# A change to a kernel

A Trainium2 kernel in raw Bass. Each change is traced through the code before it is run; then its result is given, and at the end why.

## The inputs

From the reference program:

~~~python
kernel_name = 'mk_decoder_postln_d1_seqx_r4_871be3'
~~~

The reference program's inputs, by name, type and shape:

~~~text
x: float32 [4, 1024, 256]
ctx_1024: float32 [4, 154, 256]
L0_attn_Wq: float32 [16, 256, 64]
L0_attn_Wk: float32 [16, 256, 64]
L0_attn_Wv: float32 [16, 256, 64]
L0_attn_Wp: float32 [1024, 256]
L0_attn_bp: float32 [256]
L0_xattn_conv_w: float32 [4, 256, 256]
L0_xattn_conv_b: float32 [256]
L0_ffn_Wg: float32 [256, 8]
L0_ffn_W1: float32 [8, 256, 1024]
L0_ffn_W2: float32 [8, 1024, 256]
~~~

## The kernel

This version passes the check below. Parts that the changes do not touch are left out, as marked.

~~~python
import concourse.bass as bass
from concourse import mybir
from contextlib import ExitStack
F32 = mybir.dt.float32
F32R = mybir.dt.float32r
ACT = mybir.ActivationFunctionType
ALU = mybir.AluOpType
AX = mybir.AxisListType
P = 128
BANK = 512
HILO = 2
RING = 8
# ... lines 13 to 16 left out
def build_constants(nc, ctx):
    ident = ctx.enter_context(nc.sbuf_tensor("ident", [P, P], F32))
    ones = ctx.enter_context(nc.sbuf_tensor("ones", [P, P], F32R))
    ident_zeroed = ctx.enter_context(nc.semaphore("ident_zeroed"))
    ident_ready = ctx.enter_context(nc.semaphore("ident_ready"))
    return ident, ident_zeroed, ident_ready, ones
class Route:
# ... lines 24 to 29 left out
    def __init__(self, nc, ctx, x, bp, ctx_in, conv_w, conv_b, Wg, Wp, oT_dram, xe_dram, const):
        B, N, D = x.shape
        self.B, self.N, self.D = B, N, D
        self.x, self.bp, self.ctx_in, self.conv_w, self.conv_b, self.Wg = x, bp, ctx_in, conv_w, conv_b, Wg
        self.oT_dram, self.xe_dram = oT_dram, xe_dram
        self.ident, _, _, ones = const
        self.ones = ones[:, :].bitcast(F32)
        self.CC = CC = oT_dram.shape[1]
        self.wp_rows = Wp.rearrange("(e c h) n -> h e c n", h=2, c=CC)
        self.S = S = ctx_in.shape[1]
        self.RATE = RATE = conv_w.shape[0]
        self.TB = TB = N // P
# ... lines 42 to 53 left out
        def sb(name, shape, dt=F32):
            return ctx.enter_context(nc.sbuf_tensor(name, shape, dt))
        def sem(name):
            return ctx.enter_context(nc.semaphore(name))
# ... lines 58 to 71 left out
        self.before = sb("before", [P, P])
# ... lines 73 to 116 left out
        self.xb_done = sem("xb_done")
# ... lines 118 to 120 left out
        self.o_lo_done = sem("o_lo_done")
        self.y_ready = sem("y1_ready")
        self.z_done = sem("z1_done")
# ... lines 124 to 157 left out
    LEAD = 2
# ... lines 159 to 217 left out
    def split_place(self, T):
        t = T - self.TB * (self.B - 1)
        if t > self.LEAD:
            return self.splits[0][:, T % self.SPLITS], self.splits[1][:, T % self.SPLITS], self.SPLITS
        if t == self.LEAD:
            return self.o_hi[:, :, :], self.o_lo[:, :, :], self.LEAD + 1
# ... lines 224 to 243 left out
    def load_o(self, sp, T):
# ... lines 245 to 250 left out
        sp.dma_start(buf, self.oT_dram[b, :, :, t * P:(t + 1) * P].rearrange("c p n -> p c n")).then_inc(loaded, 16)
    def load_pair(self, sp, t):
        pair = (t - self.KEPT) // 2
        sp.dma_start(self.o_pairs[pair], self.oT_dram[self.B - 1, :, :, t * P:(t + 2) * P].rearrange("c p n -> p c n")
# ... lines 255 to 266 left out
        TB, HT, TC, SM = self.TB, self.HT, self.TC, self.SM
# ... lines 268 to 332 left out
    def set_consts(self, pool):
        EX, B, CAP = self.EX, self.B, self.CAP
# ... lines 335 to 366 left out
    def send(self, pool, b, t, sent):
# ... lines 368 to 371 left out
        pool.indirect_dma_start(
            out=self.xe_dram[:, :], out_offset=bass.IndirectOffsetOnAxis(ap=self.send_to[:, T:T + 1], axis=0),
# ... lines 374 to 428 left out
        TB, EX = self.TB, self.EX
# ... lines 430 to 494 left out
        self.steps += 1
        ins.then_inc(self.dve_step, 1)
        dve.wait_ge(self.dve_step, self.steps)
    def spread(self, a):
        return a[:, :].rearrange("p (t a) -> p t a", a=1).broadcast_to([P, self.TB, self.EX])
    def over_tokens(self, a):
        return a[:, :].rearrange("p (a e) -> p a e", a=1).broadcast_to([P, self.TB, self.EX])
    def choose(self, dve, b):
        dve.wait_ge(self.logits_out, self.TB // 2 * (b + 1))
        dve.wait_ge(self.consts_set, self.CONSTS)
        work = self.work[:, :, :]
        self.step(dve, dve.tensor_reduce(self.top[:, :], self.logits[:, :, :], AX.X, ALU.max))
        dve.tensor_tensor(self.shifted_logits[:, :, :], self.logits[:, :, :], self.spread(self.top), ALU.subtract
                          ).then_inc(self.shifted, 1)
        dve.wait_ge(self.shifted, b + 1)
        self.step(dve, dve.scalar_tensor_tensor(out=work, in0=self.shifted_logits[:, :, :], scalar=0.0,
                                                in1=self.over_tokens(self.rank), op0=ALU.is_ge, op1=ALU.mult))
        self.step(dve, dve.tensor_reduce(self.first[:, :], work, AX.X, ALU.max))
        self.step(dve, dve.tensor_tensor(self.mask, self.over_tokens(self.rank), self.spread(self.first), ALU.is_equal))
    def find_gate(self, dve, b):
        dve.wait_ge(self.exp_done, b + 1)
        self.step(dve, dve.tensor_reduce(self.top[:, :], self.gates[:, :, :], AX.X, ALU.add))
        dve.reciprocal(self.gate[:, :], self.top[:, :])
    def count_masks(self, dve, b):
        dve.tensor_reduce(self.tiles_before[:, :, :], self.masks_before, AX.X, ALU.add).then_inc(self.mask_done, 1)
    def find_kept(self, dve, b, bank):
        CAP, EX, TB = float(self.CAP), self.EX, self.TB
        base = self.base[:, b, :]
        in_tile = bank[:, 0:TB * EX].rearrange("p (t e) -> p t e", t=TB)
        total = bank[:, TB * EX:(TB + 1) * EX]
        dve.wait_ge(self.count_ready, b + 1)
        dve.tensor_scalar(self.dropped[:, :, :], in_tile, -CAP, 0.0, ALU.add, ALU.max)
        dve.tensor_tensor(self.number[:, :, :], in_tile,
                          base.rearrange("p (a e) -> p a e", a=1).broadcast_to([P, TB, EX]), ALU.add)
        dve.scalar_tensor_tensor(out=self.kept[:, :, :], in0=in_tile, scalar=CAP, in1=self.mask,
                                 op0=ALU.is_lt, op1=ALU.mult)
        dve.tensor_scalar(self.taken[:, :], total, CAP, -CAP, ALU.min, ALU.add)
        dve.scalar_tensor_tensor(out=self.free_row[:, :], in0=total, scalar=CAP, in1=base, op0=ALU.min, op1=ALU.add
                                 ).then_inc(self.counts_out, 1)
    def find_numbers(self, dve, b):
        EX = self.EX
        dve.wait_ge(self.counts_out, b + 1)
        dve.tensor_reduce(self.dropped_before[:, :], self.dropped[:, :, :], AX.X, ALU.add)
        dve.tensor_reduce(self.keep[:, :], self.kept[:, :, :], AX.X, ALU.add)
        self.step(dve, dve.tensor_tensor(self.work[:, :, :], self.number[:, :, :], self.kept[:, :, :], ALU.mult))
        dve.tensor_reduce(self.row[:, :], self.work[:, :, :], AX.X, ALU.add)
    def find_free(self, dve, b):
        EX = self.EX
        dve.tensor_tensor(self.x2[:, :, self.GATE:self.GATE + 1], self.gate[:, :].rearrange("p (t a) -> p t a", a=1),
                          self.keep[:, :].rearrange("p (t a) -> p t a", a=1), ALU.mult)
        self.step(dve, dve.tensor_tensor(self.triangle[:, :, :], self.lower[:, :, :],
                                         self.taken[:, :].rearrange("p (a f) -> p a f", a=1).broadcast_to([P, EX, EX]),
                                         ALU.mult))
        self.step(dve, dve.tensor_reduce(self.free_before[:, :], self.triangle[:, :, :], AX.X, ALU.add))
    def find_place(self, dve, b):
        number, inside, work = self.number[:, :, :], self.inside[:, :, :], self.work[:, :, :]
        self.step(dve, dve.tensor_tensor(number, self.spread(self.dropped_before), self.over_tokens(self.free_before),
                                         ALU.add))
        dve.tensor_tensor(inside, number, self.over_tokens(self.taken), ALU.add)
        self.step(dve, dve.tensor_tensor(work, number, self.over_tokens(self.free_row), ALU.add))
        self.step(dve, dve.scalar_tensor_tensor(out=work, in0=inside, scalar=0.0, in1=work, op0=ALU.is_lt, op1=ALU.mult))
        self.step(dve, dve.scalar_tensor_tensor(out=work, in0=number, scalar=0.0, in1=work, op0=ALU.is_ge, op1=ALU.mult))
        self.step(dve, dve.tensor_reduce(self.place[:, :], work, AX.X, ALU.add))
    def find_rows(self, dve, b):
        tiles = slice(b * self.TB, (b + 1) * self.TB)
        self.step(dve, dve.scalar_tensor_tensor(out=self.place[:, :], in0=self.keep[:, :], scalar=0.0,
                                                in1=self.place[:, :], op0=ALU.is_equal, op1=ALU.mult))
        self.step(dve, dve.tensor_tensor(self.row[:, :], self.row[:, :], self.place[:, :], ALU.add))
        dve.tensor_copy(self.send_to[:, tiles], self.row[:, :]).then_inc(self.rows_ready, 1)
FIRST_BITES = ([("q", 0, 0), ("k", 0, 0), ("k", 0, 1), ("q", 0, 1)] + [("v", 0, m) for m in range(4)] + [("q", 1, 0)])
STEPS = tuple(tuple(line.split()) for line in (
    "early av av av pass score score pass sum av recip pass score score pass late bite bite",
    "bite norm score pass early av pass score score pass score pass late av av av",
    "av pass score score pass early av sum pass score score pass bite late av recip av",
    "pass norm score score pass early bite bite av pass score score pass late av av av"))
def bites_of(g, quarter, pairs):
    t, m = g // 2 + 1, 2 * (g % 2)
# ... lines 572 to 578 stand in the diff
    TILES = N // P
    PAIRS = B * H // 2
    PER_BATCH = H // 2
    UNITS = 2 * PAIRS
    HALVES = 2 * UNITS
    KT = N // P
    KH = KT // 2
    JT = BANK // P
    PASSES = 2 * JT
    SCALE = E ** -0.5
    T_PAIRS = TILES // 2
    GROUPS = B * T_PAIRS
    STAGED = 2 * T_PAIRS
    EARLY = 7
    IN_AV = STAGED + 5
    LATER = {(0, "pass", 0): (("x^T", 8),), (0, "score", 0): (("pass", 1, 2),), (0, "pass", 1): (("x^T", 9), ("x^T", 10)),
             (0, "pass", 2): (("x^T", 11),), (0, "score", 2): (("pass", 1, 3),), (0, "pass", 3): (("x^T", 12),),
             (1, "norm", 0): (("x^T", 13),), (1, "pass", 0): (("x^T", 14),), (1, "pass", 1): (("x^T", 15),)}
    PLACES = ("early", "late")
    BLOCK = 32
    SHARED = UNITS - 2
    LAST_TILES = TILES * (B - 1)
    assert 2 * E == P and KT == 8 and SCALE == 0.125 and N == 2 * BANK
    ident, ident_zeroed, ident_ready, one_rows = const
    ones = one_rows[:, :].bitcast(F32)
    BITES = list(FIRST_BITES)
    START_OF, END_OF = {}, {}
    for g in range(PAIRS):
        for quarter in range(4):
            START_OF[4 * g + quarter] = len(BITES)
            BITES += bites_of(g, quarter, PAIRS)
            END_OF[4 * g + quarter] = len(BITES)
    NUMBER = {bite: n for n, bite in enumerate(BITES)}
    def last_bite(b):
        return max(NUMBER["q", PER_BATCH * (b + 1) - 1, 1], NUMBER["k", PER_BATCH * (b + 1) - 1, 1],
                   NUMBER["v", PER_BATCH // 2 * (b + 1) - 1, 3])
    def lows_to(n):
        return sum(kind != "v" for kind, _, _ in BITES[:max(n + 1, 0)])
    def first_steps():
        found = [("x^T", 0), ("x^T", 1), ("bite", 0), ("bite", 1)]
        between = iter([(("x^T", 2),), (("x^T", 3),)] + [(("bite", n),) for n in range(2, 7)]
                       + [(("x^T", 4), ("x^T", 5)), (("x^T", 6), ("x^T", 7))])
        for u, i in [(0, i) for i in (0, 2, 4, 6, 1, 3, 5, 7)] + [(1, 0), (1, 1)]:
            found.append(("pass", u, i))
            found += next(between, ())
        return found + [("bite", n) for n in range(7, len(FIRST_BITES))]
    def route_steps(h):
        b, s = divmod(h, HALVES // B)
        if b > 0:
            early, late = route.plan(b - 1, s)
            if b > 1 and s < route.OVER:
                before = route.plan(b - 2, s + HALVES // B)
                early, late = before[0] + early, before[1] + late
            return early, late
        return {6: [("wp", 0)], 7: [("wp", 1)], 8: [("consts",)]}.get(s, []), []
    def steps_of(h):
        u, second = divmod(h, 2)
        seen = dict.fromkeys(STEPS[h % 4], 0)
        for name in STEPS[h % 4]:
            i = seen[name]
            seen[name] += 1
            kt = KH * second + i
            if name == "score" and h < HALVES:
                yield "score", u, kt
            if name == "pass" and u + 1 + second < UNITS:
                yield "pass", u + 1 + second, PASSES // 2 * (1 - second) + i
            if name == "bite":
                if h < HALVES and START_OF[h] + i < END_OF[h]:
                    yield "bite", START_OF[h] + i
            if name in PLACES and h < HALVES:
                yield from route_steps(h)[PLACES.index(name)]
            if name == "av" and 0 < h <= HALVES:
                yield "av", (h - 1) // 2, KH * (1 - second) + i
            if h == HALVES and name == "sum":
                yield "split", LAST_TILES
            if u > 0 and name == "sum":
                yield "sum", u - 1
            if u > 0 and name == "recip":
                yield "recip", u - 1
            if u > 0 and name == "norm":
                yield "norm", u - 1
            yield from LATER.get((h, name, i), ())
    def all_steps():
        yield from first_steps()
        for h in range(HALVES + 2):
            yield from steps_of(h)
        for t in range(1, route.LEAD + 1):
            yield "split", LAST_TILES + t
        for t in range(route.LEAD):
            yield "proj", LAST_TILES + t
    SPARE = {}
    for step in all_steps():
        if step[0] == "x^T" and step[1] >= IN_AV or step[0] == "bite" and step[1] >= EARLY or step[0] in ("sum", "proj", "old", "comp", "x2T", "logits", "count"):
            SPARE[step] = sum(len(banks) for banks in SPARE.values()) % 3,
        if step[0] == "pass":
            first = sum(len(banks) for banks in SPARE.values())
            SPARE[step] = first % 3, (first + 1) % 3
    PASS_NO = {step: n for n, step in enumerate(step for step in SPARE if step[0] == "pass")}
    with ExitStack() as ctx:
# ... lines 678 to 684 stand in the diff
        w_lo = sb("w_lo", [P, 2, 2, KC, P], F32R)
        wv_raw = sb("wv_raw", [P, KC, 4 * E])
        wv_hi = sb("wv_hi", [P, KC, 4 * E], F32R)
        wv_lo = sb("wv_lo", [P, KC, 4 * E], F32R)
        q_hi = sb("q_hi", [P, 2, N], F32R)
        q_lo = sb("q_lo", [P, 2, N], F32R)
        k_hi = sb("k_hi", [P, 2, N], F32R)
        k_lo = sb("k_lo", [P, 2, N], F32R)
        prob_sum = sb("prob_sum", [P, 2, 2, BANK])
        sums = sb("sums", [P, BANK])
        inverse = sb("inverse", [P, BANK // BLOCK])
        o_out = sb("o_out", [P, 2, BANK])
        max_of = sb("max_of", [P, 2, 2, JT, 2])
        neg_max = sb("neg_max", [P, BLOCK], F32R)
        neg_rows = sb("neg_rows", [P, BLOCK], F32R)
        shift_rows = sb("shift_rows", [P, 2, BANK], F32R)
        score_ps = [ctx.enter_context(nc.psum_tensor(f"score_ps{i}", [P, 2, BANK], F32)) for i in range(2)]
        av_ps = ctx.enter_context(nc.psum_tensor("av_ps", [P, BANK], F32))
        spare_ps = [ctx.enter_context(nc.psum_tensor(f"spare_ps{i}", [P, BANK], F32)) for i in range(3)]
        route.lead_splits = [[part[:, 0].rearrange("p (c n) -> p c n", n=P) for part in pair]
                             for pair in ((q_hi, q_lo), (k_hi, k_lo))]
        x_tok = [probs[:, 2 * b:2 + 2 * b, :, :].rearrange("p r h q -> p (r h q)")
                 .rearrange("p (t d) -> p t d", d=D) for b in range(B)]
        xT = [xT_kept[:, b % 2] for b in range(B)]
        aside = [a[:, :, :].rearrange("p c d -> p (c d)").rearrange("p (k n) -> p k n", k=KC)
                 for a in (route.wp_hi, route.wp_lo, route.x1)]
        aside.append(route.o_in[:, :, :, :].rearrange("p a c n -> p (a c n)").rearrange("p (k n) -> p k n", k=KC))
        xT_place = [(xT[b][:, 0], xT[b][:, 1]) for b in range(2)]
        xT_place += [(aside[0], aside[1]), (aside[2].bitcast(F32R), aside[3].bitcast(F32R))]
        x_in = [sem(f"x_in{b}") for b in range(B)]
        x_half_in = sem("x_half_in")
        x_transposed = sem("x_transposed")
        xT_high_done = sem("xT_high_done")
        xT_low_done = sem("xT_low_done")
        xT_stored = sem("xT_stored")
        xT_loaded = [sem(f"xT_loaded{i}") for i in range(2)]
        rows_zeroed = sem("rows_zeroed")
        rows_set = sem("rows_set")
        w_loaded = sem("w_loaded")
        w_split_hi = sem("w_split_hi")
        w_split = sem("w_split")
        wv_loaded = sem("wv_loaded")
        wv_split_hi = sem("wv_split_hi")
        wv_split = sem("wv_split")
        bite_ready = sem("bite_ready")
        bite_hi_done = sem("bite_hi_done")
        bite_lo_done = sem("bite_lo_done")
        pass_ready = sem("pass_ready")
        pass_read = sem("pass_read")
        max_done = sem("max_done")
        max_zeroed = sem("max_zeroed")
        max_found = sem("max_found")
        shift_in = [sem(f"shift_in{i}") for i in range(2)]
        score_ready = sem("score_ready")
        probs_ready = sem("probs_ready")
        prob_added = sem("prob_added")
        prob_added_here = sem("prob_added_here")
        av_ready = sem("av_ready")
        sum_ready = sem("sum_ready")
        sum_turned = sem("sum_turned")
        recip_done = sem("recip_done")
# ... lines 746 to 752 stand in the diff
            if n < STAGED:
                bank = score_ps[n % 2][:, 0, :]
            elif n < IN_AV:
                bank = av_ps[:, :]
            else:
                bank = spare(("x^T", n))[0][:, :]
            return bank.rearrange("p (k n) -> p k n", k=KC)
        def bite_bank(n):
            return score_ps[n % 2][:, 1, :] if n < EARLY else spare(("bite", n))[0]
        @block.sync
        def _(sp):
            def load_w(p):
                wait(sp, w_split, p)
                head = 2 * (p % PER_BATCH)
                for i, w in enumerate((Wq, Wk)):
                    for k in range(KC):
                        sp.dma_start(w_raw[:, i, k, :].rearrange("p (h e) -> p h e", h=2),
                                     w[head:head + 2, k * P:(k + 1) * P, :].rearrange("h d e -> d h e")
                                     ).then_inc(w_loaded, 16)
            def load_wv(t):
                wait(sp, wv_split, t)
                head = 4 * (t % (PER_BATCH // 2))
                for k in range(KC):
                    sp.dma_start(wv_raw[:, k, :].rearrange("p (h e) -> p h e", h=4),
                                 Wv[head:head + 4, k * P:(k + 1) * P, :].rearrange("h d e -> d h e")
                                 ).then_inc(wv_loaded, 16)
            def move_shift(u):
                sp.wait_ge(max_done, u + 1)
                wait(sp, score_ready, KT * (u - 1))
                for r in range(P // BLOCK):
                    rows = neg_rows[r * BLOCK:r * BLOCK + 2 * JT, :]
                    heads = shift_rows[0:E + 1:E, u % 2, :].rearrange("h (j r i) -> h r j i", j=JT, i=BLOCK)
                    sp.dma_start(heads[:, r].bitcast(F32), rows.bitcast(F32)).then_inc(shift_in[u % 2], 16)
            def store_o(u):
                sp.wait_ge(o_done, u + 1)
                b, hp, c = u // (2 * PER_BATCH), u // 2 % PER_BATCH, u % 2
                sp.dma_start(oT_dram[b, hp, :, c * BANK:(c + 1) * BANK], o_out[:, u % 2, :]
                             ).then_inc(o_stored[u % 2], 16)
            def load_x(b, tiles, done):
                sp.dma_start(x_tok[b][:, tiles], x[b].rearrange("(t p) d -> p t d", p=P)[:, tiles]).then_inc(done, 16)
            def wait_o(T):
                b, t = divmod(T, TILES)
                if t == 0:
                    for i in range(2):
                        sp.wait_ge(o_stored[i], 16 * PER_BATCH * (b + 1))
            def store_xT(b):
                sp.wait_ge(xT_low_done, T_PAIRS * (b + 1))
                for part in range(HILO):
                    sp.dma_start(xT_dram[b - 2, :, part], xT_place[b][part].bitcast(F32)).then_inc(xT_stored, 16)
            def load_xT(b):
                sp.wait_ge(xT_stored, 16 * HILO * 2)
                sp.wait_ge(bite_ready, last_bite(b - 2) + 1)
                for part in range(HILO):
                    sp.dma_start(xT[b][:, part].bitcast(F32), xT_dram[b - 2, :, part]).then_inc(xT_loaded[b - 2], 16)
            load_x(0, slice(0, TILES // 2), x_half_in)
            load_w(0)
            load_x(0, slice(TILES // 2, TILES), x_in[0])
            load_wv(0)
            load_x(1, slice(0, TILES), x_in[1])
            load_x(2, slice(0, TILES), x_in[2])
            load_x(3, slice(0, TILES), x_in[3])
            load_w(1)
            load_wv(1)
            load_w(2)
            sp.wait_ge(rows_set, 2)
            move_shift(0)
            for h in range(HALVES):
                u, second = divmod(h, 2)
                g, quarter = divmod(h, 4)
                for name, *at in route_steps(h)[0]:
                    if name == "load_x":
                        route.load_x(sp, *at)
                    if name == "load_o":
                        wait_o(at[0])
                        route.load_o(sp, *at)
                    if name == "load_cw":
                        route.load_cw(sp, *at)
# ... lines 830 to 854 left out
                if h == HALVES - 5:
                    sp.wait_ge(av_ready, KT * (UNITS - 4))
                    weights.load(sp, 0, 0)
# ... lines 858 to 867 left out
        @block.gpsimd
        def _(pool):
# ... lines 870 to 886 left out
            def add(u, kt):
# ... lines 888 to 892 left out
                if kt == 1:
                    wait(pool, sum_ready, u - 1)
                    pool.tensor_tensor(out, probs[:, (n - 1) % RING, heads], probs[:, n % RING, heads], ALU.add
                                       ).then_inc(prob_added, 1)
                else:
                    pool.wait_ge(prob_added, done)
                    pool.tensor_tensor(out, out, probs[:, n % RING, heads], ALU.add).then_inc(prob_added, 1)
# ... lines 900 to 941 left out
        @block.tensor
        def _(pe):
# ... lines 944 to 1015 left out
            def weigh(u, kt):
# ... lines 1017 to 1025 left out
                for hd in range(2):
                    last = pe.matmul(av_ps[hd * E:(hd + 1) * E, :], v[:, quad % 2, kt, 2 * first_head + hd, :],
                                     probs[:, n % RING, hd, :], start=(kt == 0), stop=(kt == KT - 1))
# ... lines 1029 to 1091 left out
        @block.scalar
        def _(act):
# ... lines 1094 to 1105 left out
            def exp(u, kt):
# ... lines 1107 to 1115 left out
                act.activation(probs[:, n % RING], score_ps[n % 2][:, :, :], ACT.Exp).then_inc(probs_ready, 1)
# ... lines 1117 to 1144 left out
        @block.vector
        def _(dve):
# ... lines 1147 to 1176 left out
            def add_here(u, kt):
# ... lines 1178 to 1180 left out
                if kt == 1:
                    dve.wait_ge(sum_ready, u - 1)
                    dve.tensor_tensor(out, probs[:, (n - 1) % RING, 1], probs[:, n % RING, 1], ALU.add
                                      ).then_inc(prob_added_here, 1)
                else:
                    dve.wait_ge(prob_added_here, (KT - 1) * (u - SHARED) + kt - 1)
                    dve.tensor_tensor(out, out, probs[:, n % RING, 1], ALU.add).then_inc(prob_added_here, 1)
# ... lines 1188 to 1221 left out
                    add_here(UNITS - 1, at[1] + 2)
                if name == "pass":
                    read_pass(*at)
                if name == "sum":
                    turn_sum(*at)
                if name == "recip":
                    invert(*at)
                if name == "norm":
                    normalise(*at)
                if name == "split":
                    route.split_low(dve, *at)
                if name == "proj":
                    route.add_projected(dve, *at, *spare((name, *at)))
                if name == "aggr":
                    route.aggregate(dve, *at)
                if name == "scale":
                    route.find_scale(dve, *at)
                if name == "old":
                    route.place_old(dve, *at, *spare((name, *at)))
                if name == "comp":
                    route.add_compressed(dve, *at, *spare((name, *at)))
                if name == "stats2":
                    b, i = at
                    route.rows_stats(dve, b, range(4 * i, 4 * i + 4), route.sum_done, route.PLACES * b)
                if name == "logits":
                    route.read_logits(dve, *at, *spare((name, *at)))
                if name == "choose":
                    route.choose(dve, *at)
                if name == "weigh":
                    route.find_gate(dve, *at)
                    route.count_masks(dve, *at)
                if name == "count":
                    route.find_kept(dve, *at, *spare((name, *at)))
                if name == "numbers":
                    route.find_numbers(dve, *at)
                if name == "gate":
                    route.find_free(dve, *at)
                if name == "place":
                    route.find_place(dve, *at)
                if name == "rows":
                    route.find_rows(dve, *at)
class ExpertWeights:
    PIECES = 4
    def __init__(self, nc, ctx, W1, W2, raw):
        _, D, HID = W1.shape
        self.W1, self.W2 = W1, W2
        self.shapes = ([P, D // P, HID], [P, HID // P, D])
        self.raw = raw
        self.loaded = [ctx.enter_context(nc.semaphore(f"w{i + 1}_in")) for i in range(2)]
        self.high_done = [ctx.enter_context(nc.semaphore(f"w{i + 1}_hi_done")) for i in range(2)]
        self.split = [ctx.enter_context(nc.semaphore(f"w{i + 1}_split")) for i in range(2)]
    def add_parts(self, nc, ctx, second_high, second_low):
        def part(name, shape):
            return self.flat(ctx.enter_context(nc.sbuf_tensor(name, shape, F32R)))
        first, second = self.shapes
        self.high = [[part("w1_hi", first), self.flat(second_high)], [part(f"w2_hi{i}", second) for i in range(2)]]
        self.low = [[part("w1_lo", first), self.flat(second_low)], [part(f"w2_lo{i}", second) for i in range(2)]]
    def flat(self, w):
        return w[:, :, :].rearrange("p a b -> p (a b)")
    def parts(self, i, e):
        return [w[i][e % 2].rearrange("p (a b) -> p a b", a=self.shapes[i][1]) for w in (self.high, self.low)]
    def load(self, sp, i, e):
        if e > 0:
            self.wait_split(sp, i, e - 1)
        W = (self.W1, self.W2)[i]
        sp.dma_start(self.raw[i].rearrange("p (a b) -> p a b", a=self.shapes[i][1]),
                     W[e].rearrange("(k p) n -> p k n", p=P)).then_inc(self.loaded[i], 16)
    def piece(self, w, j):
        size = w.shape[1] // self.PIECES
        return w[:, j * size:(j + 1) * size]
    def split_high(self, act, i, e, j):
        act.wait_ge(self.loaded[i], 16 * (e + 1))
        act.activation(self.piece(self.high[i][e % 2], j), self.piece(self.raw[i], j), ACT.Copy
                       ).then_inc(self.high_done[i], 1)
    def split_low(self, eng, i, e, pieces=range(PIECES)):
        for j in pieces:
            eng.wait_ge(self.high_done[i], self.PIECES * e + j + 1)
            eng.tensor_tensor(self.piece(self.low[i][e % 2], j), self.piece(self.raw[i], j),
# ... lines 1300 to 1306 stand in the diff
    KC = D // P
    HC = HID // P
    ROWL = xe_dram.shape[1]
    ID, GATE = D, D + 1
    R = B * N // EX
    RT = R // P
    TB = N // P
    HT = route.HT
    EARLY = 2
    LATE = EARLY
    WHOLE = 2 * EARLY
    PASSES = [(e, 0, B - 1) for e in range(EARLY)] + [(e, B - 1, RT) for e in range(EARLY)]
    PASSES += [(e, 0, RT) for e in range(EARLY, EX)]
    FIRST_ROW = [0, 0, 3, 2] + [0] * (EX - EARLY)
    GROUPS = [(0,), (1,), (2, 3)] + [(p,) for p in range(WHOLE, len(PASSES))]
    TILES_TO = [sum(t1 - t0 for _, t0, t1 in PASSES[:p]) for p in range(len(PASSES) + 1)]
    END = len(PASSES) - 1
    XE_RING = 4
    HALF = HC // 2
    b = B - 1
    T0 = TB * b
    FIRST, SECOND = slice(0, HT), slice(HT, TB)
    assert RT == B == 4 and R == BANK and HC == 8 and HALF * P == BANK
    ident = route.ident
    with ExitStack() as ctx:
        def sb(name, shape, dt=F32):
            return ctx.enter_context(nc.sbuf_tensor(name, shape, dt))
        def sem(name):
            return ctx.enter_context(nc.semaphore(name))
        def split_pair(name, shape):
            return sb(name + "_hi", shape, F32R), sb(name + "_lo", shape, F32R)
        h = split_pair("h", [P, HC, R])
        route.add_splits([part[:, :, :] for part in h])
        slots = probs[:, :, :, :].rearrange("p r h q -> p (r h q)")
        slot = 2 * BANK
        assert (XE_RING - 1) * RT * ROWL <= 4 * slot and 2 * RT * D <= 2 * slot and 2 * R <= slot
        weights.add_parts(nc, ctx, route.wp_hi, route.wp_lo)
        y = slots[:, 0:2 * RT * D].rearrange("p (i t d) -> p i t d", i=2, t=RT)
        h_act = slots[:, 2 * slot:2 * slot + 2 * R].rearrange("p (i r) -> p i r", i=2)
        xe = slots[:, RING * slot - XE_RING * RT * ROWL:].rearrange("p (i t d) -> p i t d", i=XE_RING, t=RT)
        xeT = split_pair("xeT", [P, KC, R])
        stats = sb("stats3", [P, 2, RT, 6])
        moments = sb("moments3", [P, 2, RT, 2])
        root = sb("root3", [P, 2, RT])
        scale = sb("scale3", [P, 2, RT])
        xeT_ps = ctx.enter_context(nc.psum_tensor("xeT_ps", [P, KC, R], F32))
        h_ps = [ctx.enter_context(nc.psum_tensor(f"h_ps{i}", [P, R], F32)) for i in range(2)]
        y_bank = [ctx.enter_context(nc.psum_tensor(f"y_ps{i}", [P, BANK], F32)) for i in range(RT)]
        y_ps = [bank[:, 0:D] for bank in y_bank]
        half_sum_done = sem("half_sum_done")
        late_sent = sem("late_sent")
        xe_early_in = [sem(f"xe_early_in{i}") for i in range(EARLY)]
        xe_in = [sem(f"xe_in{i}") for i in range(XE_RING)]
        xeT_ready = sem("xeT_ready")
        xeT_hi_done = sem("xeT_hi_done")
        xeT_done = sem("xeT_done")
        h_ready = sem("h_ready")
        gelu_done = sem("gelu_done")
        h_hi_done = sem("h_hi_done")
        h_done = sem("h_done")
        y_ready = sem("y_ready")
        z_done = sem("z3_done")
        sent = [sem(f"out_sent{i}") for i in range(2)]
        stats_done = sem("stats3_done")
        moments_done = sem("moments3_done")
# ... lines 1372 to 1378 stand in the diff
        out_rows = out.rearrange("b n d -> (b n) d")
        LAST = HC - 1
        products = ((0, 0), (0, 1), (1, 0))
        proj_bank = [y_bank[2 + t % 2] for t in range(TB)]
        old_bank, comp_bank = [xeT_ps[:, k, :] for k in range(KC)]
        x2T_bank = [xeT_ps[:, g % KC, :] for g in range(TB // 2)]
        late_bank = y_bank[B - 1]
        first_h_ps = [h_ps[0], h_ps[1], y_bank[0], y_bank[1], y_bank[2], y_bank[3], h_ps[0], h_ps[1]]
        half_h_ps = {LATE: h_ps, LATE + 1: y_bank[0:2]}
        def xe_place(e):
            return (e + 1) % XE_RING
        def rows_of(p):
            _, t0, t1 = PASSES[p]
            return slice(FIRST_ROW[p] * P, (FIRST_ROW[p] + t1 - t0) * P)
        def group_rows(g):
            rows = [rows_of(p) for p in GROUPS[g]]
            return slice(min(r.start for r in rows), max(r.stop for r in rows))
        def h_bank(p, c):
            return first_h_ps[c] if p == 0 else h_ps[c % 2]
        def y_place(p, t):
            return y_ps[FIRST_ROW[p] + t - PASSES[p][1]]
        def h_low(eng, p, c):
            rows = rows_of(p)
            n = p * HC + c
            eng.wait_ge(h_hi_done, n + 1)
            eng.wait_ge(gelu_done, n + 1)
            eng.tensor_tensor(h[1][:, c, rows], h_act[:, n % 2, rows], h[0][:, c, rows].bitcast(F32), ALU.subtract
                              ).then_inc(h_done, 1)
        def half_chunks(part, p, i):
            return part[:, HALF * i:HALF * (i + 1), rows_of(p)]
        def half_act(i):
            return h_act[:, i, :].rearrange("p (c n) -> p c n", c=HALF)
        @block.sync
        def _(sp):
            def load_xe(e, t0, t1, done):
                wait_sent(sp, e - XE_RING)
                rows = xe_dram[e * R + t0 * P:e * R + t1 * P, :]
                sp.dma_start(xe[:, xe_place(e), t0:t1], rows.rearrange("(t p) d -> p t d", p=P)).then_inc(done, 16)
            route.load_pair(sp, route.KEPT + 2)
            sp.wait_ge(route.sent, 16 * TB * (B - 1))
            load_xe(0, 0, B - 1, xe_early_in[0])
            weights.load(sp, 1, 0)
            route.load_new(sp, b)
            route.load_cw(sp, b)
            sp.wait_ge(route.x1_low_done, 2)
            sp.wait_ge(route.x1_done, T0 + 2)
            route.move(sp, b, (0, 1))
            weights.load(sp, 0, 1)
            sp.wait_ge(route.x1_low_done, 3)
            sp.wait_ge(route.x1_done, T0 + 4)
            route.move(sp, b, (2, 3))
            load_xe(1, 0, B - 1, xe_early_in[1])
            weights.load(sp, 1, 1)
            weights.load(sp, 0, 2)
            sp.wait_ge(late_sent, 16 * TB)
            for e in range(EARLY):
                load_xe(e, B - 1, RT, xe_in[e])
            load_xe(EARLY, 0, RT, xe_in[EARLY])
            weights.load(sp, 1, 2)
            for e in range(EARLY + 1, EX):
                weights.load(sp, 0, e)
                load_xe(e, 0, RT, xe_in[e % XE_RING])
                weights.load(sp, 1, e)
        @block.gpsimd
        def _(pool):
            def send(p):
                e, t0, t1 = PASSES[p]
                for t in range(t0, t1):
                    pool.wait_ge(out_done, TILES_TO[p] + t - t0 + 1)
                    token = xe[:, xe_place(e), t, ID:ID + 1].bitcast(mybir.dt.uint32)
                    pool.indirect_dma_start(out=out_rows, out_offset=bass.IndirectOffsetOnAxis(ap=token, axis=0),
                                            in_=y[:, e % 2, t, :], in_offset=None).then_inc(sent[e % 2], 16)
            route.number_tokens(pool, b)
            weights.split_low(pool, 0, 0)
            weights.split_low(pool, 1, 0)
            for t in (2, 0):
                route.add_moved(pool, b, t, route.sum_done)
            for c in range(HC):
                h_low(pool, 0, c)
            for t in range(TB):
                route.send(pool, b, t, late_sent)
            send(0)
            for p in range(WHOLE, END):
                weights.split_low(pool, 0, p - 1)
                if p == WHOLE:
                    send(LATE)
                weights.split_low(pool, 1, p - 1)
# ... lines 1466 to 1474 left out
        @block.tensor
        def _(pe):
# ... lines 1477 to 1492 left out
            def up(p, chunks):
                rows = rows_of(p)
                pe.wait_ge(xeT_done, group_of(p) + 1)
                weights.wait_split(pe, 0, PASSES[p][0])
                w = weights.parts(0, PASSES[p][0])
# ... lines 1498 to 1510 left out
            def up_late(p):
                rows = rows_of(p)
                pe.wait_ge(xeT_done, group_of(p) + 1)
                w = weights.parts(0, PASSES[p][0])
# ... lines 1515 to 1527 left out
            def down(p, tiles, chunks):
                w = weights.parts(1, PASSES[p][0])
# ... lines 1530 to 1538 left out
            def down_begins(p):
                weights.wait_split(pe, 1, PASSES[p][0])
                wait(pe, z_done, TILES_TO[min(p, LATE) if p < WHOLE else p])
            for t in range(route.LEAD, TB):
                if t == 6:
                    transpose_rows(0)
                if t > route.LEAD + 1:
                    pe.wait_ge(route.z_done, T0 + t - 1)
                route.project(pe, T0 + t, proj_bank[t])
# ... lines 1548 to 1592 left out
        @block.scalar
        def _(act):
# ... lines 1595 to 1617 left out
            def split_w1(e, pieces=range(weights.PIECES)):
# ... lines 1619 to 1622 left out
                for j in pieces:
                    weights.split_high(act, 0, e, j)
            def split_w2(e):
# ... lines 1626 to 1629 left out
                for j in range(weights.PIECES):
                    weights.split_high(act, 1, e, j)
# ... lines 1632 to 1639 left out
            for t in range(route.LEAD + 1, 5):
# ... lines 1641 to 1658 left out
            split_w1(1, range(2, weights.PIECES))
# ... lines 1660 to 1694 left out
        @block.vector
        def _(dve):
# ... lines 1697 to 1738 left out
            def project_next(t):
                route.split_low(dve, T0 + t + 1)
                route.add_projected(dve, T0 + t, proj_bank[t])
# ... lines 1742 to 1748 left out
            route.add_projected(dve, T0 + 5, proj_bank[5])
            route.split_low(dve, T0 + 7)
            rows_low(0)
            for t in (6, 7):
                route.add_projected(dve, T0 + t, proj_bank[t])
            route.aggregate(dve, 0, b, SECOND)
            route.find_scale(dve, 0, b, SECOND, 1)
            route.norm_last(dve, 0, [(t, route.x1[:, t, :]) for t in (5, 4)], route.x1_low_done)
            route.place_old(dve, b, old_bank)
            route.rows_stats(dve, b, range(HT - 1), route.sum_done, route.PLACES * b)
            for t in (4, 6):
                route.add_moved(dve, b, t, half_sum_done)
                route.rows_stats(dve, b, range(t, t + 2), half_sum_done, -2)
            route.add_compressed(dve, b, comp_bank)
            route.rows_stats(dve, b, range(HT - 1, HT), route.sum_done, route.PLACES * b)
            route.aggregate(dve, 1, b)
            route.find_scale(dve, 1, b)
            route.norm_last(dve, 1, [(t, route.x2[:, t, 0:D]) for t in range(HT)], route.x2_low_done)
            weights.split_low(dve, 0, 1, range(1))
            route.x2T_out_here(dve, b, 1, x2T_bank[1])
            weights.split_low(dve, 0, 1, range(1, 2))
            route.x2T_out_here(dve, b, 3, x2T_bank[3])
            weights.split_low(dve, 0, 1, range(2, weights.PIECES))
            weights.split_low(dve, 1, 1, range(2))
            route.read_all_logits(dve, b, late_bank)
            route.choose(dve, b)
            route.count_masks(dve, b)
            rows_low(1)
            route.find_kept(dve, b, late_bank)
            route.find_gate(dve, b)
            route.find_numbers(dve, b)
            route.find_free(dve, b)
            route.find_place(dve, b)
            route.find_rows(dve, b)
            weights.split_low(dve, 1, 1, range(2, weights.PIECES))
            for c in range(2):
                h_low(dve, 1, c)
            add_gated(0)
            for c in range(2, 4):
                h_low(dve, 1, c)
            find_moments(0)
            for c in range(4, HC):
                h_low(dve, 1, c)
            norm(0)
            rows_low(LATE)
            add_rows(1)
            for p in range(LATE, WHOLE):
                for i in range(2):
                    half_low(p, i)
            rows_low(LATE + 1)
            weights.split_low(dve, 0, 2)
            add_rows(LATE)
            add_rows(LATE + 1)
            for p in range(WHOLE, END + 1):
                for c in range(HC):
                    h_low(dve, p, c)
                    if p == WHOLE and c < weights.PIECES:
                        weights.split_low(dve, 1, 2, range(c, c + 1))
                if p < END:
                    rows_low(LATE + 2 + p - WHOLE)
                if p == WHOLE:
                    norm(1)
                    norm(LATE)
                    norm(LATE + 1)
                else:
                    norm(p - 1)
                if p < END:
                    add_rows(p)
            for t in range(RT):
                add_rows(END, range(t, t + 1))
                if t > 0:
                    norm(END, slice(t - 1, t))
            norm(END, slice(RT - 1, RT))
def build(nc, x, ctx_in, Wq, Wk, Wv, Wp, bp, conv_w, conv_b, Wg, W1, W2, out):
    B, N, D = x.shape
    H = Wq.shape[0]
    ROWL = D + 4
    oT_dram = nc.dram_tensor("o_transposed", [B, H // 2, P, N], F32, kind="Internal").ap()
    xT_dram = nc.dram_tensor("x_transposed", [B - 2, P, HILO, D // P, N], F32, kind="Internal").ap()
    xe_dram = nc.dram_tensor("expert_rows", [B * N, ROWL], F32, kind="Internal").ap()
    with ExitStack() as ctx:
        const = build_constants(nc, ctx)
        route = Route(nc, ctx, x, bp, ctx_in, conv_w, conv_b, Wg, Wp, oT_dram, xe_dram, const)
        probs = ctx.enter_context(nc.sbuf_tensor("probs", [P, RING, 2, BANK], F32))
# ... lines 1833 to 1840 stand in the diff
    import numpy as _np
    import concourse.bacc as _bacc
    from concourse import mybir as _mybir
    from concourse.bass_utils import run_bass_kernel_spmd as _run
    nc = _bacc.Bacc("TRN2", target_bir_lowering=False, num_devices=1)
    arrays, args = {}, []
    for name in _INS:
        a = _np.ascontiguousarray(inputs[name])
        arrays[f"in_{name}_dram"] = a
        args.append(nc.dram_tensor(f"in_{name}_dram", a.shape, _mybir.dt.from_np(a.dtype), kind="ExternalInput").ap())
    shape = inputs['x'].shape
    args.append(nc.dram_tensor("out_dram", shape, _mybir.dt.float32, kind="ExternalOutput").ap())
    build(nc, *args)
    r = _run(nc, [arrays], core_ids=[0])
    return r.results[0]["out_dram"]
~~~

## The check

Each version is built for the chip and then run in the instruction-level simulator with its race detector on. The run must end, and the outputs must be finite and agree with the reference within bounds. A version can fail by a data race, a semaphore race, a deadlock, NaN or inf, wrong values, a read of memory that it has not written, or a refusal by the build. The simulator fills memory that was never written with NaN and refuses most reads of bytes that still belong to an earlier tile.

## Change 1, to the kernel above

~~~diff
--- before.py
+++ after.py
@@ -572,7 +572,7 @@
     planned = ((("k", g + 1, 0), ("k", g + 1, 1)), (("v", t, m),), (("q", g + 1, 1),),
                (("v", t, m + 1), ("q", g + 2, 0)))[quarter]
     return [(kind, of, n) for kind, of, n in planned if of < (pairs // 2 if kind == "v" else pairs)]
-def build_attention(nc, x, Wq, Wk, Wv, oT_dram, xT_dram, const, route, probs, v, weights):
+def build_attention(nc, x, Wq, Wk, Wv, oT_dram, xT_dram, const, route, probs, v, weights, block, signals):
     B, N, D = x.shape
     H, _, E = Wq.shape
     KC = D // P
@@ -678,7 +678,7 @@
         def sb(name, shape, dt=F32):
             return ctx.enter_context(nc.sbuf_tensor(name, shape, dt))
         def sem(name):
-            return ctx.enter_context(nc.semaphore(name))
+            return signals.enter_context(nc.semaphore(name))
         xT_kept = sb("xT_kept", [P, 2, HILO, KC, N], F32R)
         w_raw = sb("w_raw", [P, 2, KC, P])
         w_hi = sb("w_hi", [P, 2, 2, KC, P], F32R)
@@ -746,7 +746,6 @@
         recip_spread = sem("recip_spread")
         o_done = sem("o_done")
         o_stored = [sem(f"o_stored{i}") for i in range(2)]
-        block = ctx.enter_context(nc.Block())
         def spare(step):
             return [spare_ps[bank] for bank in SPARE[step]]
         def xT_bank(n):
@@ -1300,7 +1299,7 @@
                                self.piece(self.high[i][e % 2], j).bitcast(F32), ALU.subtract).then_inc(self.split[i], 1)
     def wait_split(self, eng, i, e):
         eng.wait_ge(self.split[i], self.PIECES * (e + 1))
-def build_tail(nc, route, weights, probs, xe_dram, out):
+def build_tail(nc, route, weights, probs, xe_dram, out, block):
     EX = route.EX
     B, N, D = out.shape
     HID = weights.shapes[0][2]
@@ -1372,7 +1371,6 @@
         root_done = sem("root3_done")
         scale_done = sem("scale3_done")
         out_done = sem("out_done")
-        block = ctx.enter_context(nc.Block())
         def wait_sent(eng, e):
             if e >= 0:
                 eng.wait_ge(sent[e % 2], 16 * RT * (e // 2 + 1))
@@ -1833,8 +1831,10 @@
         v = ctx.enter_context(nc.sbuf_tensor("v", [P, 2, N // P, 4, Wq.shape[2]], F32))
         weights = ExpertWeights(nc, ctx, W1, W2, [v[:, i].rearrange("p k h e -> p (k h e)") for i in range(2)])
         route.place_last_tiles([probs[:, i:i + 2].rearrange("p r h q -> p (r h q)") for i in (0, 2)])
-        build_attention(nc, x, Wq, Wk, Wv, oT_dram, xT_dram, const, route, probs, v, weights)
-        build_tail(nc, route, weights, probs, xe_dram, out)
+        signals = ctx.enter_context(ExitStack())
+        block = ctx.enter_context(nc.Block(no_gpsimd_drain=True))
+        build_attention(nc, x, Wq, Wk, Wv, oT_dram, xT_dram, const, route, probs, v, weights, block, signals)
+        build_tail(nc, route, weights, probs, xe_dram, out, block)
 _INS = ['x', 'ctx_1024', 'L0_attn_Wq', 'L0_attn_Wk', 'L0_attn_Wv', 'L0_attn_Wp', 'L0_attn_bp',
         'L0_xattn_conv_w', 'L0_xattn_conv_b', 'L0_ffn_Wg', 'L0_ffn_W1', 'L0_ffn_W2']
 def kernel(**inputs):
~~~

### Trace

1. Hunks in order.
 - `build_attention` gains `block, signals`.
 - Its `sem()` enters semaphores into `signals`, which outlives the function. `sb()` and the PSUM tensors stay on the inner `ctx`.
 - Its own `nc.Block()` is removed.
 - `build_tail` gains `block`, and its own `nc.Block()` is removed.
 - `build` makes `signals`, opens one `nc.Block(no_gpsimd_drain=True)`, and traces both functions in it. No wait, increment or address is added.

2. Semaphores. Could a tail semaphore take the number of a live attention semaphore? The attention ones now live in `signals`, entered on the outer `ctx`, so they are not released before the tail creates `h_ready`, `xeT_done` and the rest. Reuse is closed by `return signals.enter_context(nc.semaphore(name))`. The core has 256, of which some are reserved. The printed attention names come to about 60, the tail prints about 30 and the weights 6. Route's are partly left out, so the total is not formed, but nothing printed points at the limit.

3. What the removed block boundary did. Formerly the attention block ended on all engines before the tail block began, and that separated reuse of the released storage. Now each engine runs from its last attention instruction straight into its first tail instruction. Engines have their own instruction streams and meet only through semaphores (the Trainium skill, the architecture overview). So every tail tensor placed on attention bytes needs its own wait.

4. Which bytes coincide? Both functions allocate from the same point after `probs` and `v`, and attention's `ctx` closes in between. `xeT_ps` is `[P, KC, R]`, unpacked as `old_bank, comp_bank`, so KC=2 and D=256. N=1024 from `N == 2 * BANK`. HC=8 gives HID=1024.
 - Attention, KiB per partition: `xT_kept` 0-32, `w_raw` 32-34, `w_hi` 34-38, `w_lo` 38-42, `wv_raw` 42-44, `wv_hi` 44-46, `wv_lo` 46-48, `q_hi` 48-56, `q_lo` 56-64, `k_hi` 64-72, `k_lo` 72-80, `prob_sum` 80-88, then `sums`, `inverse`, `o_out`.
 - Tail: `h_hi`, `h_lo` 0-32, `w1_hi` 32-40, `w2_hi0` 40-48, `w2_hi1` 48-56, `w1_lo` 56-64, `w2_lo0` 64-72, `w2_lo1` 72-80, `xeT` 80-88, `stats3` from 88.
 This assumes stack-like placement, which entering and leaving the contexts suggests.

5. `h` on `xT_kept`. Can a tail write meet a live read? The last reads of `xT_kept` are bites, finished well before the last scores. ACT's `exp` works on scores that PE issued later, so a write by ACT into `h` follows them. `w1_hi` on `w_raw`, `w_hi` and `w_lo` is old in the same way. No fault is seen here.

6. `w1_lo` on `q_lo`. `q_lo` is not dead at the end of attention: `route.lead_splits` is built from `((q_hi, q_lo), (k_hi, k_lo))`. `all_steps` ends with `split` of LAST_TILES+1 and +2, then `proj` of LAST_TILES and LAST_TILES+1. With LEAD=2, tiles T0 and T0+1 sit in the lead splits: T0 in `q_hi`/`q_lo`, T0+1 in `k_hi`/`k_lo`. PE reads them as its last attention work.

7. Who writes 56-72 first in the tail? Pool runs `route.number_tokens(pool, b)`, then `weights.split_low(pool, 0, 0)`, then `weights.split_low(pool, 1, 0)`. The first writes `low[0][0]` = `w1_lo` = `q_lo`. The second writes `w2_lo0` = `k_hi`. Does any wait tie Pool to PE's projections? `split_low` waits only `eng.wait_ge(self.high_done[i], self.PIECES * e + j + 1)`, thresholds 1, 2, 3, 4.

8. Does `high_done` carry the order instead? ACT increments it after `act.wait_ge(self.loaded[i], 16 * (e + 1))`. For i=0 that load was issued in attention at `h == HALVES - 5`, behind `av_ready`, before the last projections exist. ACT's lines before `range(route.LEAD + 1, 5)` and inside `split_w1` are left out. No printed wait there concerns PE having read the lead splits. Before the change no such wait was needed, because the block end supplied it.

9. Pool's own late attention work includes the sums: `prob_added` and `sum_ready` for the last units. These precede `recip`, `norm`, the o store, the o load, the split and the projection of T0. Pool therefore leaves attention early and can reach `split_low(pool, 0, 0)` while DVE and PE are still on T0. The write of `w1_lo` and the matmul read of `q_lo` are then unordered. Nothing printed orders the split that writes `q_lo` with it either.

10. PSUM. Attention holds 2+2+1+3 = 8 banks and the tail holds 2+2+4 = 8. So `y_bank[1..3]` lies on `spare_ps[0..2]`. The tail's PE starts with `route.project(pe, T0 + 2, proj_bank[2])` into `y_bank[2]` = `spare_ps[1]`. Its `pe.wait_ge(route.z_done, ...)` is only for `t > route.LEAD + 1`, so tiles 2 and 3 have none. DVE's `add_projected` for T0 and T0+1 reads two of the three spare banks. The split of T0+2 comes before those reads in the list, so its completion orders nothing about them. Which two banks they are depends on `route.plan`, which is left out. It is a second possible conflict, on a bank that one engine writes while another reads.

11. `probs` and `xe`. SP's `load_xe(0, ...)` writes floats 5072-6112 of `probs`, ring slots 4 and 5, which the last unit's av reads. It waits on `route.sent`. Storing the last o waits `o_done`, which follows that av, and SP must do it before loading the last tiles. SP's own order likely covers this, though lines 858-867 are left out.

12. The block's end. `no_gpsimd_drain=True` leaves final scatters to explicit waits; Pool's last lines are left out. Whether two `@block.sync` bodies in one block are accepted, the Trainium skill does not say, and nothing printed shows a refusal.

13. Weighing. Semaphore lifetimes were handled, but storage lifetimes were not. Released attention bytes and banks are reused with no added wait, while `q_lo`, `k_hi` and the spare banks are in use to the last attention step. The Pool write of `w1_lo` against PE's read of T0's low part is the clearest unordered pair, and the early `project` into `spare_ps[1]` is next. A hidden wait could close one, but hardly all, since the old boundary made them needless. Forecast: a data race.

Verdict before the run: it fails with a data race (chance of passing: 17 in 100).

### Result

The version failed with a data race.

~~~text
PsumBankConflict: PSUM bank conflict (core 0): PE WRITE(y_ps2) and the earlier DVE READ(spare_ps1) both use PSUM bank 6, partitions 0-31, and nothing orders them: the earlier instruction is DVE instruction #1834 and engine PE is only synchronized with DVE instructions through #1833.
Prior Instruction I-22405 : DVE TensorTensor wait:S[xb_done]>=7 out=[dt.float32@x1_set:[[2048, 128], [1, 256]]] in=[dt.float32@spare_ps1_set:[[512, 128], [1, 256]], dt.float32@x1_set:[[2048, 128], [1, 256]]] op=AluOpType.add  update:S[z1_done]++1
Current Instruction I-22786 :  PE Matmult wait:S[o_lo_done]>=27 out=[dt.float32@y_ps2_set:[[512, 128], [1, 256]]] in=[dt.float32r@wp_hi_set:[[2048, 128], [1, 256]], dt.float32r@o_hi_set:[[1024, 128], [1, 128]]] start_tensor_calc=True stop_tensor_calc=False tile_size=(128, 128) tile_position=(0, 0) 
~~~

## Trying a fix

Step 10 found it: `y_ps2` over `spare_ps1`, bank 6. DVE #1834 raises `z1_done` for T0; the matmul's `o_lo_done` >= 27 reaches only #1833. PE needs `z_done` before tiles 2 and 3; Pool needs T0 + 2 for steps 7 to 9's overlap.

~~~diff
--- before.py
+++ after.py
@@ -1447,4 +1447,5 @@
                     pool.indirect_dma_start(out=out_rows, out_offset=bass.IndirectOffsetOnAxis(ap=token, axis=0),
                                             in_=y[:, e % 2, t, :], in_offset=None).then_inc(sent[e % 2], 16)
+            pool.wait_ge(route.z_done, T0 + 2)
             route.number_tokens(pool, b)
             weights.split_low(pool, 0, 0)
@@ -1541,6 +1542,5 @@
                 if t == 6:
                     transpose_rows(0)
-                if t > route.LEAD + 1:
-                    pe.wait_ge(route.z_done, T0 + t - 1)
+                pe.wait_ge(route.z_done, T0 + t - 1)
                 route.project(pe, T0 + t, proj_bank[t])
             up(0, range(4))
~~~

Counts 25 and 26 put the T0 and T0+1 bank reads before the writes of `y_bank[2]` and `y_bank[3]`. Pool's wait for 26 follows both projections, hence the reads of `q_lo` and `k_hi`. Every awaited increment comes from attention work, so no deadlock is expected. The main risk is another reuse in left-out tail lines that the old block end ordered; the printed chains seem to cover the rest. Chance of passing: 73 in 100.

The patched version passed the check.

The patched version passed, though it was not run on a chip. The PE wait is a cure: it puts each bank's read before its rewrite. The two waits were run only together. "Pool needs T0 + 2" is not shown, since it guesses at left-out lines of ACT and Pool. It may be more order than needed, and it can give up the overlap of `number_tokens` with the last projections. The one block stays.

## Why change 1 failed

A PSUM bank passed from one part to the next needs an order from the last reader to the new writer. Before the change the end of attention's own block supplied it. The Trainium skill's PSUM page says that a TensorE write and a VectorE read in one bank and quadrant at once raise `PSUM_COLLISION`, with mostly wrong data for the reader. A chip is exposed too (not run).

The trace in hindsight. The trace forecast the right kind of failure but ranked the real pair second: step 10 calls it "a second possible conflict".

- Step 13, "the clearest unordered pair": the message does not name `w1_lo` and `q_lo`, and the patched version adds a Pool wait for them. A left-out wait may order them.
- Step 3, "needs its own wait": too strong, since a chain of existing waits can also carry the order, as steps 5 and 11 argue.
- Step 2, "about 60" and "about 30": the printed names create 41 and 24.
- Step 9, "These precede": at `h == HALVES`, `steps_of` yields the split of T0 just before the last unit's `sum`, so nothing printed puts the last unit's sums before that split. That Pool "leaves attention early" and that the two accesses are "then unordered" rest on left-out lines of Pool and ACT.
- Step 11, "floats 5072-6112": three tiles of 260 floats end at 5852. The ring slots, 4 and 5, are right.

Steps 8, 10, 11 and 12 met left-out lines, and step 4 assumed placement. The message confirms the bank overlay, and the run shows that the build accepts two bodies per engine in one block.

To carry over. When two blocks are merged into one, map the PSUM banks and SBUF bytes that the second part reuses, and for each engine's first access there find a wait, or a chain of waits, that covers the last conflicting access by another engine, and off TensorE a wait or an explicit drain that covers the engine's own last conflicting access. A wait on an earlier instruction of that reader, here the split before the read, does not cover it.
